# A change to a kernel

A Trainium2 kernel in raw Bass. Each change is traced through the code before it is run; then its result is given, and at the end why.

## The inputs

From the reference program:

~~~python
kernel_name = 'mk_seq_postln_d1_jaxref_r8_9871b7'
_drawn_inputs = setup_inputs
def setup_inputs(seed: int=0):
    np.random.seed(seed)
    _w = jnp.asarray
    def _L0_attn_setup():
        import jax, jax.numpy as jnp
        import numpy as np
        N_LAYER = 12
        N_HEAD = 16
        N_EMBD = 128
        key = jax.random.key(seed)
        k0, k1, k2 = jax.random.split(key, 3)
        B, T, C = (4, 256, N_EMBD)
        inputs_embeds = jax.random.normal(k0, (B, T, C), dtype=jnp.float32)
        Wqkv = jax.random.normal(k1, (N_LAYER, 3 * C, C), dtype=jnp.float32) * 0.0002
        bqkv = jnp.zeros((N_LAYER, 3 * C), dtype=jnp.float32)
        Wproj = jax.random.normal(k2, (N_LAYER, C, C), dtype=jnp.float32) * 0.0002
        bproj = jnp.zeros((N_LAYER, C), dtype=jnp.float32)
        return {'inputs_embeds': inputs_embeds, 'Wqkv': Wqkv, 'bqkv': bqkv, 'Wproj': Wproj, 'bproj': bproj}
    _L0_attn_in = _L0_attn_setup()
    def _L0_ffn_setup():
        import jax, jax.numpy as jnp
        import numpy as np
        DIM = 128
        HIDDEN = 384
        SCALE = 1.0 / 127.0
        def _dequant(w_int, dtype):
            return w_int.astype(dtype) * jnp.asarray(SCALE, dtype)
        key = jax.random.key(seed)
        k_x, k_g, k_u, k_d = jax.random.split(key, 4)
        x = jax.random.normal(k_x, (4, 256, DIM), dtype=jnp.float32)
        w_gate = jax.random.randint(k_g, (HIDDEN, DIM), -127, 128, dtype=jnp.int32)
        w_up = jax.random.randint(k_u, (HIDDEN, DIM), -127, 128, dtype=jnp.int32)
        w_down = jax.random.randint(k_d, (DIM, HIDDEN), -127, 128, dtype=jnp.int32)
        return {'x': x, 'w_gate': w_gate, 'w_up': w_up, 'w_down': w_down}
    _L0_ffn_in = _L0_ffn_setup()
    _d = {'L0_attn_inputs_embeds': _L0_attn_in['inputs_embeds'], 'L0_attn_Wqkv': _L0_attn_in['Wqkv'], 'L0_attn_bqkv': _L0_attn_in['bqkv'], 'L0_attn_Wproj': _L0_attn_in['Wproj'], 'L0_attn_bproj': _L0_attn_in['bproj'], 'L0_ffn_w_gate': _L0_ffn_in['w_gate'], 'L0_ffn_w_up': _L0_ffn_in['w_up'], 'L0_ffn_w_down': _L0_ffn_in['w_down']}
    _x0 = _d['L0_attn_inputs_embeds']
    _d['L0_attn_inputs_embeds'] = jax.random.normal(jax.random.fold_in(jax.random.key(seed), 1), (16, 256, 128), dtype=_x0.dtype)
    del _x0
    return _d
def setup_inputs(seed=0):
    import zlib
    import numpy as np
    out = dict(_drawn_inputs(seed))
    spreads = {'L0_attn_bqkv': (0.0, 0.8), 'L0_attn_bproj': (0.0, 0.1)}
    factors = {'L0_attn_Wqkv': 8.0, 'L0_attn_Wproj': 8.0}
    for name, (base, spread) in spreads.items():
        noise = np.random.default_rng([zlib.crc32(name.encode()), seed]).standard_normal(out[name].shape)
        drawn = base * np.exp(spread * noise) if base else spread * noise
        out[name] = jnp.asarray(drawn.astype(out[name].dtype))
    for name, factor in factors.items():
        out[name] = (out[name] * factor).astype(out[name].dtype)
    return out
~~~

## The kernel

This version passes the check below. Parts that the changes do not touch are left out, as marked.

~~~python
from contextlib import ExitStack
import numpy as np
import concourse.bass as bass
from concourse import mybir
F32 = mybir.dt.float32
F32R = mybir.dt.float32r
I32 = mybir.dt.int32
ALU = mybir.AluOpType
ACT = mybir.ActivationFunctionType
AX_X = mybir.AxisListType.X
P = 128
LAYERS = 12
BATCHES = 16
T = 256
HEADS = 16
HEAD = P // HEADS
QUAD = 32
QUADS = P // QUAD
GROUPS = 4
GB = BATCHES // GROUPS
PAIRS = BATCHES // 2
HIDDEN = 384
HC = HIDDEN // P
TILES = BATCHES * T // P
CT = 4
CHUNKS = TILES // CT
EPS = 1e-5
WARM_START = 6
LOW_LAYER = 2
WHOLE = 2
SPLIT = BATCHES - WHOLE
SPLIT_PAIRS = PAIRS - 1
CENTRE_LAYER = 4
SCALE_ATT = float(np.float32(1.0) / np.sqrt(np.float32(HEAD)))
SCALE_W = float(np.float32(1.0 / 127.0))
WQ, WK, WV, WP = 0, QUADS * P, (QUADS + 1) * P, (QUADS + 2) * P
BQ = (QUADS + 3) * P
BK, BV, BP = BQ + QUAD, BQ + QUAD + P, BQ + QUAD + 2 * P
WCOLS = BP + 1
C_ID, C_PROJ, C_BLK, C_HOT = 0, P, 2 * P, 2 * P + QUAD
C_ONE = C_HOT + GB
C_OWN = C_ONE + 1
CCOLS = C_OWN + 1
S_H, S_B, S_MU, SCOLS = 0, P, 2 * P, 2 * P + 2
def build(nc, x_tok, x_chan, weights, ffn_weights, consts, out):
    x_v = x_tok.rearrange("p (t c) -> p t c", t=TILES)
    out_v = out.rearrange("(n t p) c -> n p t c", p=P, t=CT)
    with ExitStack() as ctx:
        def sb(name, shape, dt=F32):
            return ctx.enter_context(nc.sbuf_tensor(name, shape, dt))
        def sem(name):
            return ctx.enter_context(nc.semaphore(name))
        ps = ctx.enter_context(nc.psum_tensor("ps", [P, 8, 512], F32))
        WARM_BANK = 7
        HALF_BANKS = (slice(0, 4), slice(4, 8))
        GK_BANKS = (2, 3, 0, 1)
        ROWS_BANK = 6
        M_BANKS = (6, 7, 4, 5)
        H_BANKS = (0, 1, 4, 5)
        SHIFT_BANK = 3
        B_WHOLE_BANK = 7
        PAIR_BANKS = (slice(2, 4), slice(6, 8), slice(0, 2), slice(4, 6))
        A_BANKS = (0, 1, 1, 6)
        NUB_FIRST_BANK, NU_ROWS_BANK = 2, 6
        NUB_BANKS = (0, 2, 3, 7)
        Z_FIRST_BANK = 3
        Z_BANK, HT_BANK, DOWN_BANK = 4, 5, 6
        GATE_BANKS, UP_BANKS = (0, 2, 7), (1, 3, 0)
        cst = sb("cst", [P, CCOLS])
        ident = cst[:, C_ID:C_ID + P]
        project = cst[:, C_PROJ:C_PROJ + P]
        blk = cst[:, C_BLK:C_BLK + QUAD]
        one_hot = cst[:, C_HOT:C_HOT + GB]
        own_rows = cst[:, C_OWN:C_OWN + 1]
        xt = sb("xt", [P, TILES, P + 1])
        xchan = sb("xchan", [P, BATCHES * T])
        gram_raw = sb("gram_raw", [P, BATCHES, P + 1])
        gram = sb("gram", [P, BATCHES, P])
        state_hi = sb("state_hi", [P, BATCHES, SCOLS], F32R)
        state_lo = sb("state_lo", [P, BATCHES, SCOLS], F32R)
        state_hi_f = state_hi[:].bitcast(F32)
        state_lo_f = state_lo[:].bitcast(F32)
        state_whole = sb("state_whole", [P, WHOLE, P + 2])
        b_whole = sb("b_whole", [P, WHOLE, P])
        step = sb("step", [P, BATCHES, P])
        step_hi = sb("step_hi", [P, BATCHES, P], F32R)
        step_lo = sb("step_lo", [P, BATCHES, P], F32R)
        step_hi_f = step_hi[:].bitcast(F32)
        s_rows = sb("s_rows", [P, QUADS, 2 * P])
        s_quad_hi = sb("s_quad_hi", [P, 2 * P], F32R)
        s_quad_lo = sb("s_quad_lo", [P, 2 * P], F32R)
        s_hi = sb("s_hi", [P, QUADS, 2 * P], F32R)
        s_lo = sb("s_lo", [P, QUADS, 2 * P], F32R)
        wq_hi = sb("wq_hi", [P, QUADS * P], F32R)
        wq_lo = sb("wq_lo", [P, QUADS * P], F32R)
        gk = sb("gk", [P, BATCHES, P])
        mt = sb("mt", [P, BATCHES, QUAD])
# ... lines 98 to 122 left out
        nu_own = sb("nu_own", [P, GB, P])
        silu_first = sb("silu_first", [P, 1])
        xc = sb("xc", [P, 2, CT * P])
        z = sb("z", [P, 2, CT, P])
        sq = sb("sq", [P, CT, P])
        var1 = sb("var1", [P, CT])
        ve1 = sb("ve1", [P, CT])
        rstd1 = sb("rstd1", [P, CT])
        minus_half = sb("minus_half", [P, CT])
        h1 = sb("h1", [P, 2, CT, P])
        ht_hi = sb("ht_hi", [P, CT * P], F32R)
        ht_lo = sb("ht_lo", [P, CT * P], F32R)
        y = sb("y", [P, CT, P])
        sq2 = sb("sq2", [P, CT, P])
        var2 = sb("var2", [P, CT])
        ve2 = sb("ve2", [P, CT])
        rstd2 = sb("rstd2", [P, CT])
        bsum = gram_raw[:, :, 0:P]
        whole_b_out = ps[:, B_WHOLE_BANK, 2 * P:4 * P].rearrange("p (b c) -> p b c", b=WHOLE)
        o = xchan
        xt_flat = xt[:, :, :].rearrange("p t c -> p (t c)")
        half_cols = HC * CT * P
        sg = xt_flat[:, 0:half_cols].rearrange("p (j t) -> p j t", j=HC)
        hid = xt_flat[:, half_cols:2 * half_cols].rearrange("p (j t) -> p j t", j=HC)
        nu_b = gram
        x_in = [sem(f"x_in{i}") for i in range(PAIRS)]
        x_first = slice(0, 2), slice(2, 4)
        xchan_in = [sem(f"xchan_in{c}") for c in range(CHUNKS)]
        cst_in = sem("cst_in")
        fw_in = sem("fw_in")
        w_in = [sem("w_in0"), sem("w_in1")]
        out_done = sem("out_done")
        warm_set = sem("warm_set")
        zeros_set = sem("zeros_set")
        gram_done = sem("gram_done")
        gram_copied = sem("gram_copied")
        means_ready = sem("means_ready")
# ... lines 160 to 184 left out
        s_done = sem("s_done")
# ... lines 186 to 191 left out
        s_hi_ready = sem("s_hi_ready")
        s_lo_ready = sem("s_lo_ready")
# ... lines 194 to 201 left out
        b_whole_done = sem("b_whole_done")
        b_whole_ready = sem("b_whole_ready")
        u_done = sem("u_done")
        b_hi_ready = sem("b_hi_ready")
# ... lines 206 to 225 left out
        gate_done = sem("gate_done")
        up_done = sem("up_done")
        silu_ready = sem("silu_ready")
        hid_ready = sem("hid_ready")
        down_done = sem("down_done")
        y_ready = sem("y_ready")
        var2_ready = sem("var2_ready")
        ve2_ready = sem("ve2_ready")
        rstd2_ready = sem("rstd2_ready")
        o_ready = sem("o_ready")
        block = ctx.enter_context(nc.Block())
        def group(tile, g):
            return tile[:, GB * g:GB * (g + 1), :]
        def loop(eng, count):
            return nc.Fori(0, count, engines=(eng.engine,), hint_back_edge=True)
        def every_layer(layer):
            for k in range(LAYERS):
                layer(k % 2, lambda per, count, k=k: per * k + count, k == LAYERS - 1, k == 0)
        def split_group(tile, g):
            return tile[:, GB * g:min(GB * (g + 1), SPLIT), :]
        def products(k):
            return ps[:, k, :].rearrange("p (b c) -> p b c", b=GB)
        def one_product(k, b):
            return ps[:, k, P * (b % GB):P * (b % GB + 1)]
        def mu_column(b):
            return means[:, QUAD * (b // GB) + b % GB:QUAD * (b // GB) + b % GB + 1]
        def nu_column(b):
            return nu_part[:, QUAD * (b // GB) + b % GB:QUAD * (b // GB) + b % GB + 1]
        def z_bank(n):
            return Z_FIRST_BANK if isinstance(n, int) and n == 0 else Z_BANK
        def by_group(part):
            return part.rearrange("p (g b) k -> p g k b", b=GB)
        def s_banks(h):
            return ps[:, HALF_BANKS[h], 0:2 * P]
        def n_banks(h):
            return ps[:, HALF_BANKS[h], 2 * P:4 * P]
        def pair_banks(e):
            return PAIR_BANKS[e % len(PAIR_BANKS)]
        halves = (slice(0, CT // 2), slice(CT // 2, CT))
        def down_half(h):
            return ps[:, (DOWN_BANK, HT_BANK)[h], :].rearrange("p (t c) -> p t c", t=CT)[:, halves[h], :]
        @block.sync
        def _(sp):
# ... lines 269 to 277 left out
            sp.dma_start(fw_int[:, :], ffn_weights).then_inc(fw_in, 16)
            for k in range(LAYERS - 2):
                sp.wait_ge(n_done, 2 * k + 2)
                sp.wait_ge(shift_ready, k + 1)
# ... lines 282 to 298 left out
        def _(pool):
# ... lines 300 to 304 left out
            def centre(c, slot):
                pool.wait_ge(xchan_in[c], 16)
                nc.gpsimd.tensor_tensor(
                    xc[:, slot, :].rearrange("p (b t) -> p b t", b=2),
                    xchan[:, bass.ds(c * (CT * P), CT * P)].rearrange("p (b t) -> p b t", b=2),
                    neg_mu0[:, bass.ds(c * 2, 2)].unsqueeze(2).to_broadcast([P, 2, T]), ALU.add).then_inc(xc_ready, 1)
            def layer(s, at, last, first):
                def low_of_wq():
                    pool.wait_ge(wq_hi_ready, at(1, 1))
                    nc.gpsimd.tensor_tensor(wq_lo[:, :], w[:, s, WQ:WQ + QUADS * P], wq_hi[:, :].bitcast(F32),
                                            ALU.subtract).then_inc(wq_lo_ready, 1)
                def split_quad():
                    pool.wait_ge(s_high_half_ready, at(1, 1))
                    nc.gpsimd.tensor_copy(s_quad_hi[:, :], s_rows[:, QUADS - 1, :]).then_inc(s_quad_hi_ready, 1)
                    pool.wait_ge(s_quad_hi_ready, at(1, 1))
                    nc.gpsimd.tensor_tensor(s_quad_lo[:, :], s_rows[:, QUADS - 1, :], s_quad_hi[:, :].bitcast(F32),
                                            ALU.subtract).then_inc(s_quad_lo_ready, 1)
                def sum_of_b(g):
                    nc.gpsimd.tensor_tensor(split_group(bsum, g), split_group(state_hi_f, g)[:, :, S_B:S_B + P],
                                            split_group(state_lo_f, g)[:, :, S_B:S_B + P],
                                            ALU.add).then_inc(bsum_ready, 1)
                def bq_products():
                    pool.wait_ge(m_ready, at(GROUPS, GROUPS))
                    nc.gpsimd.tensor_tensor(bqp[:, :, :], mt[:, :, :],
                                            w[:, s, BQ:BQ + QUAD].unsqueeze(1).to_broadcast([P, BATCHES, QUAD]),
                                            ALU.mult).then_inc(bqp_ready, 1)
                if last:
                    pool.wait_ge(b_lo_ready, at(SPLIT_PAIRS, SPLIT_PAIRS))
                    pool.wait_ge(kdiag_ready, at(1, 1))
                    sum_of_b(0)
                    low_of_wq()
                    bq_products()
                    split_quad()
                    for g in range(1, GROUPS):
                        sum_of_b(g)
                    return
                low_of_wq()
                split_quad()
                bq_products()
                for g in range(GROUPS):
                    pool.wait_ge(step_hi_ready, at(GROUPS, g + 1))
                    nc.gpsimd.tensor_tensor(split_group(step_lo, g), split_group(step, g), split_group(step_hi_f, g),
                                            ALU.subtract).then_inc(step_lo_ready, 1)
                if at(1, 0) == 1:
                    pool.wait_ge(ffn_chain, 2)
                    nc.gpsimd.tensor_tensor(wgu_lo[:, :], fw[:, 0:2 * HIDDEN], wgu_hi[:, :].bitcast(F32),
                                            ALU.subtract).then_inc(ffn_w_ready, 1)
                if at(1, 0) == CENTRE_LAYER:
                    pool.wait_ge(means_ready, 2)
                    centre(0, 0)
                    centre(1, 1)
            every_layer(layer)
            def rstd(n, ve, ve_ready, r, r_ready):
                pool.wait_ge(ve_ready, n + 1)
                nc.gpsimd.tensor_tensor(r[:, :], ve[:, :], minus_half[:, :], ALU.pow).then_inc(r_ready, 1)
            def rstd1_part(n):
                rstd(n, ve1, ve1_ready, rstd1, rstd1_ready)
            def norm2(n):
                rstd(n, ve2, ve2_ready, rstd2, rstd2_ready)
                pool.wait_ge(rstd2_ready, n + 1)
                nc.gpsimd.tensor_tensor(
                    o[:, bass.ds(n * (CT * P), CT * P)].rearrange("p (t c) -> p t c", t=CT), y[:, :, :],
                    rstd2[:, :].unsqueeze(2).to_broadcast([P, CT, P]), ALU.mult).then_inc(o_ready, 1)
            def chunk(c, slot, ahead=4):
                if ahead >= 2:
                    pool.wait_ge(h1_ready, (c + 1) * CT + CT)
                    rstd1_part(c + 2)
                if ahead > 0:
                    norm2(c)
                if ahead >= 4:
                    pool.wait_ge(z_done, c + 3)
                    centre(c + 4, slot)
# ... lines 377 to 390 left out
        def _(act):
            per = TILES // PAIRS
            act.dma_start(xt[:, x_first[1], :], x_v[:, x_first[1], :]).then_inc(x_in[0], 16)
            for i in range(2, PAIRS, 2):
                act.dma_start(xt[:, per * i:per * (i + 1), :], x_v[:, per * i:per * (i + 1), :]).then_inc(x_in[i], 16)
            act.wait_ge(warm_set, 1)
            nc.scalar.activation(silu_first[:, :], warm[:, 0:1], ACT.Silu)
            for pair in range(PAIRS):
                act.wait_ge(gram_done, pair + 1)
                nc.scalar.mul(gram_raw[:, 2 * pair:2 * pair + 2, :],
                              ps[:, pair, 0:2 * (P + 1)].rearrange("p (b c) -> p b c", b=2), 1.0 / T).then_inc(gram_copied, 1)
            def layer(s, at, last, first):
                for g in range(GROUPS):
                    act.wait_ge(gk_done, at(GROUPS, g + 1))
                    nc.scalar.copy(group(gk, g), products(GK_BANKS[g])).then_inc(gk_ready, 1)
                act.wait_ge(w_in[s], at(8, 16 - 8 * s))
                if not first:
                    act.wait_ge(n_done, at(2, 0))
                nc.scalar.copy(wq_hi[:, :], w[:, s, WQ:WQ + QUADS * P]).then_inc(wq_hi_ready, 1)
                act.wait_ge(s_done, at(2, 1))
                nc.scalar.copy(s_rows[:, 0:2, :], s_banks(0)[:, 0:2, :]).then_inc(s_low_half_ready, 1)
                act.wait_ge(s_done, at(2, 2))
                for i in range(0, QUADS, 2):
                    if i and not first:
                        act.wait_ge(b_whole_ready, at(1, 1))
                    nc.scalar.copy(s_hi[:, i:i + 2, :], s_banks(1)[:, i:i + 2, :]).then_inc(s_hi_ready, 1)
                if last:
                    return
                def step_high(g):
                    act.wait_ge(step_ready, at(GROUPS, g + 1))
                    nc.scalar.copy(split_group(step_hi, g), split_group(step, g)).then_inc(step_hi_ready, 1)
                def h_high(g):
                    act.wait_ge(h_done, at(GROUPS, g + 1))
                    split = split_group(state_hi, g)[:, :, S_H:S_H + P]
                    if split.shape[1] < GB:
                        nc.scalar.copy(state_whole[:, :, 0:P], products(H_BANKS[g])[:, GB - WHOLE:, :]).then_inc(h_whole_ready, 1)
                    nc.scalar.copy(split, products(H_BANKS[g])[:, 0:split.shape[1], :]).then_inc(h_hi_ready, 1)
                step_high(0)
                step_high(1)
                step_high(2)
                h_high(0)
                step_high(3)
                h_high(1)
                h_high(2)
                h_high(3)
                for e in range(PAIRS):
                    two = pair_banks(e)
                    act.wait_ge(u_done, at(PAIRS, e + 1))
                    nc.scalar.copy(gram[:, 2 * e:2 * e + 2, :], ps[:, two, 0:P]).then_inc(gram_ready, 1)
                    if e < SPLIT_PAIRS:
                        nc.scalar.copy(state_hi[:, 2 * e:2 * e + 2, S_B:S_B + P], ps[:, two, P:2 * P]).then_inc(b_hi_ready, 1)
                    if first and e == 4:
                        act.wait_ge(fw_in, 16)
                        nc.scalar.copy(fw[:, 0:2 * HIDDEN], fw_int[:, 0:2 * HIDDEN]).then_inc(ffn_chain, 1)
                if first:
                    nc.scalar.mul(fw[:, 2 * HIDDEN:], fw_int[:, 2 * HIDDEN:], SCALE_W).then_inc(wd_scaled, 1)
                    act.wait_ge(ffn_chain, 1)
                    nc.scalar.copy(wgu_hi[:, :], fw[:, 0:2 * HIDDEN]).then_inc(ffn_chain, 1)
            every_layer(layer)
            def nub_copy(g):
                if g == 0:
                    act.wait_ge(nub_done, 2)
                    nc.scalar.copy(nu_b[:, 2:GB, :], products(NUB_BANKS[0])[:, 2:GB, :]).then_inc(nub_ready, 1)
                else:
                    nc.scalar.copy(group(nu_b, g), products(NUB_BANKS[g])).then_inc(nub_ready, 1)
            def norm1(n, slot):
                act.wait_ge(rstd1_ready, n + 1)
                if not isinstance(n, int) or n:
                    act.wait_ge(y_ready, n)
                for t in range(CT):
                    nc.scalar.activation(h1[:, slot, t, :], z[:, slot, t, :], ACT.Copy, scale=rstd1[:, t:t + 1])\
                        .then_inc(h1_ready, 1)
            def ht_copy(n):
                act.wait_ge(ht_done, n + 1)
                nc.scalar.copy(ht_hi[:, :], ps[:, HT_BANK, :]).then_inc(ht_hi_ready, 1)
            def gate(n, j):
                act.wait_ge(gate_done, n * HC + (j + 1))
                nc.scalar.activation(sg[:, j, :], ps[:, GATE_BANKS[j], :], ACT.Silu, scale=SCALE_W).then_inc(silu_ready, 1)
            def chunk(c, slot, last=False):
                gate(c, 0)
                if c == 0:
                    gate(c, 1)
                if not last:
                    norm1(c + 1, 1 - slot)
                if c:
                    gate(c, 1)
                gate(c, 2)
                if not last:
                    ht_copy(c + 1)
            act.wait_ge(nub_done, 1)
            nc.scalar.copy(nu_b[:, 0:2, :], products(NUB_FIRST_BANK)[:, 0:2, :]).then_inc(nub_ready, 1)
            norm1(0, 0)
            ht_copy(0)
            for g in range(GROUPS):
                nub_copy(g)
            for c in range(CHUNKS):
                chunk(c, c % 2, last=c == CHUNKS - 1)
        @block.vector
        def _(dve):
            nc.vector.memset(warm[:, :], 0.0).then_inc(warm_set, 1)
            dve.wait_ge(cst_in, 16)
            nc.vector.tensor_copy(state_hi[:, :, S_B:S_B + P], ident.unsqueeze(1).to_broadcast([P, BATCHES, P])).then_inc(b_set, 1)
            nc.vector.tensor_copy(b_whole[:, :, :], ident.unsqueeze(1).to_broadcast([P, WHOLE, P])).then_inc(b_whole_ready, 1)
            nc.vector.memset(var1[:, :], 0.0).then_inc(hid_ready, HC)
            dve.wait_ge(gram_copied, PAIRS)
            dve.wait_ge(zeros_set, 3)
            nc.vector.tensor_copy(means_by_group, gram_raw[:, :, P].rearrange("p (g b) -> p g b", b=GB).unsqueeze(2)
                                  .to_broadcast([P, GROUPS, 2, GB])).then_inc(mu_ready, PAIRS)
            nc.vector.tensor_copy(mu0[:, :], gram_raw[:, :, P]).then_inc(means_ready, 1)
            nc.vector.tensor_scalar(neg_mu0[:, :], gram_raw[:, :, P], -1.0, None, ALU.mult).then_inc(means_ready, 1)
            dve.wait_ge(mu_ready, PAIRS)
            dve.wait_ge(b_set, 1)
            dve.wait_ge(b_lo_ready, SPLIT_PAIRS)
            def a_part(g):
                dve.wait_ge(a_done, g + 1)
                nc.vector.tensor_tensor(group(a_cent, g), products(A_BANKS[g]),
                                        project.unsqueeze(1).to_broadcast([P, GB, P]), ALU.add).then_inc(a_ready, 1)
            def nu_columns():
                dve.wait_ge(shift_ready, LAYERS)
                nc.vector.tensor_tensor(nu_part[:, :].rearrange("p (g r) -> p g r", r=QUAD)[:, :, 0:GB],
                                        shift[:, :, 0].rearrange("p (g b) -> p g b", b=GB),
                                        mu0[:, :].rearrange("p (g b) -> p g b", b=GB), ALU.add).then_inc(nu_part_ready, 1)
            def layer(s, at, last, first):
# ... lines 514 to 517 left out
                dve.wait_ge(rows_ready, at(1, 1))
                nc.vector.tensor_tensor(kdiag[:, :, :], rows[:, 0:P].unsqueeze(1).to_broadcast([P, GB, P]),
                                        one_hot.unsqueeze(2).to_broadcast([P, GB, P]), ALU.mult).then_inc(kdiag_ready, 1)
                if s == 1 and at(1, 0) == 1:
                    dve.wait_ge(wd_scaled, 1)
                    nc.vector.tensor_reduce(wd_mean[:, :], wd, AX_X, ALU.add).then_inc(wd_summed, 1)
                    dve.wait_ge(wd_summed, 1)
                    nc.vector.tensor_scalar(wd_mean[:, :], wd_mean[:, :], 1.0 / P, None, ALU.mult).then_inc(wd_meaned, 1)
                    dve.wait_ge(wd_meaned, 1)
                    nc.vector.tensor_tensor(wd, wd, wd_mean[:, :].unsqueeze(2).to_broadcast([P, HC, P]),
                                            ALU.subtract).then_inc(ffn_w_ready, 1)
                if at(1, 0) == LOW_LAYER:
                    dve.wait_ge(ffn_w_ready, 2)
                    nc.vector.tensor_reduce(low_most[:, :], wgu_lo[:].bitcast(F32), AX_X, ALU.max,
                                            apply_absolute_value=True).then_inc(low_most_ready, 1)
                if at(1, 0) == LOW_LAYER + 2:
                    dve.wait_ge(low_row_in, 16)
                    nc.vector.tensor_reduce(low_all[:, :], low_row[:, :], AX_X, ALU.max).then_inc(low_all_ready, 1)
                    dve.wait_ge(low_all_ready, 1)
                    nc.vector.tensor_scalar(low_flag[:, :], low_all[:, :], 1.0, None, ALU.min).then_inc(low_flag_ready, 1)
                if at(1, 0) == LAYERS - 2:
                    dve.wait_ge(w_in[1 - s], 16 * LAYERS // 2)
                    nc.vector.tensor_reduce(wp_mean[:, :], w[:, 1 - s, WP:WP + P], AX_X, ALU.add).then_inc(wp_chain, 1)
                    dve.wait_ge(wp_chain, 1)
                    nc.vector.tensor_scalar(wp_mean[:, :], wp_mean[:, :], 1.0 / P, None, ALU.mult).then_inc(wp_chain, 1)
                    dve.wait_ge(wp_chain, 2)
                    nc.vector.tensor_scalar(wp_cent[:, :], w[:, 1 - s, WP:WP + P], wp_mean[:, :], None,
                                            ALU.subtract).then_inc(wp_chain, 1)
                if not last:
                    nc.vector.tensor_copy(by_group(state_hi[:, :, S_MU:SCOLS]), means_by_group).then_inc(mu_hi_set, 1)
                    dve.wait_ge(mu_hi_set, at(1, 1))
                    nc.vector.tensor_tensor(by_group(state_lo[:, :, S_MU:SCOLS]), means_by_group,
                                            by_group(state_hi_f[:, :, S_MU:SCOLS]), ALU.subtract).then_inc(mu_split, 1)
                    nc.vector.tensor_copy(state_whole[:, :, P:P + 2].rearrange("p b k -> p k b"),
                                          means_by_group[:, GROUPS - 1, :, GB - WHOLE:]).then_inc(mu_split, 1)
                def take_blocks(g):
                    dve.wait_ge(m_done, at(GROUPS, g + 1))
                    nc.vector.tensor_tensor(group(mt, g), ps[:, M_BANKS[g], 0:P].rearrange("p (b i) -> p b i", b=GB),
                                            blk.unsqueeze(1).to_broadcast([P, GB, QUAD]), ALU.mult).then_inc(m_ready, 1)
                def take_s():
                    dve.wait_ge(s_done, at(2, 1))
                    nc.vector.tensor_copy(s_rows[:, 2:4, :], s_banks(0)[:, 2:4, :]).then_inc(s_high_half_ready, 1)
                def low_of_s(i):
                    dve.wait_ge(s_hi_ready, at(2, i // 2 + 1))
                    nc.vector.tensor_tensor(s_lo[:, i:i + 2, :], s_banks(1)[:, i:i + 2, :], s_hi[:, i:i + 2, :].bitcast(F32),
                                            ALU.subtract).then_inc(s_lo_ready, 1)
                def add_identity(g):
                    if g % 2 == 0:
                        dve.wait_ge(n_done, at(2, g // 2 + 1))
                    j = g % 2
                    nc.vector.tensor_tensor(group(step, g), n_banks(g // 2)[:, :, P * j:P * (j + 1)],
                                            (project if last else ident).unsqueeze(1).to_broadcast([P, GB, P]),
                                            ALU.add).then_inc(step_ready, 1)
                for g in range(GROUPS):
                    take_blocks(g)
                take_s()
                if not first:
                    dve.wait_ge(b_whole_done, at(1, 0))
                    nc.vector.tensor_copy(b_whole[:, :, :], whole_b_out).then_inc(b_whole_ready, 1)
                low_of_s(0)
                low_of_s(2)
                def bq_sums():
                    dve.wait_ge(bqp_ready, at(1, 1))
                    nc.vector.tensor_reduce(mbq[:, :], bqp[:, :, :], AX_X, ALU.add).then_inc(mbq_ready, 1)
                if last:
                    bq_sums()
                add_identity(0)
                add_identity(1)
                if not last:
                    bq_sums()
                if not last:
                    add_identity(2)
                    add_identity(3)
                def take_shift():
                    dve.wait_ge(shift_done, at(1, 1))
                    nc.vector.tensor_scalar(shift[:, :, 0], ps[:, SHIFT_BANK, 0:BATCHES], w[:, s, BP:BP + 1], None,
                                            ALU.add).then_inc(shift_ready, 1)
                if last:
# ... lines 596 to 599 left out
                    add_identity(3)
                    return
                for g in range(GROUPS):
                    if g == 1:
# ... lines 604 to 627 left out
            def z_part(c, n, slot):
                dve.wait_ge(z_done, n + 1)
                nc.vector.tensor_tensor(
                    z[:, slot].rearrange("p (b t) c -> p b t c", b=2),
                    ps[:, z_bank(n), :].rearrange("p (b t c) -> p b t c", b=2, t=2),
                    nu_b[:, bass.ds(c * 2, 2), :].unsqueeze(2).to_broadcast([P, 2, 2, P]), ALU.add).then_inc(z_ready, 1)
            def var_part(n, tile, ready, y_first, square, var, var_ready, ve, ve_ready):
                dve.wait_ge(ready, n + y_first)
                for t in range(CT):
                    nc.vector.tensor_tensor_reduce(out=square[:, t, :], in0=tile[:, t, :], in1=tile[:, t, :], scale=1.0,
                                                   scalar=0.0, op0=ALU.mult, op1=ALU.add,
                                                   accum_out=var[:, t:t + 1]).then_inc(var_ready, 1)
                dve.wait_ge(var_ready, n * CT + CT)
                nc.vector.tensor_scalar(ve[:, :], var[:, :], 1.0 / P, EPS, ALU.mult, ALU.add).then_inc(ve_ready, 1)
            def var1_part(n, slot):
                var_part(n, z[:, slot], z_ready, 1, sq, var1, var1_ready, ve1, ve1_ready)
            def ht_part(n):
                dve.wait_ge(ht_hi_ready, n + 1)
                nc.vector.tensor_tensor(ht_lo[:, :], ps[:, HT_BANK, :], ht_hi[:, :].bitcast(F32),
                                        ALU.subtract).then_inc(ht_lo_ready, 1)
            def hid_part(n, j):
                dve.wait_ge(silu_ready, n * HC + (j + 1))
                dve.wait_ge(up_done, n * HC + (j + 1))
                nc.vector.scalar_tensor_tensor(hid[:, j, :], ps[:, UP_BANKS[j], :], SCALE_W, sg[:, j, :],
                                               ALU.mult, ALU.mult).then_inc(hid_ready, 1)
            def y_part(n, slot):
                dve.wait_ge(down_done, n + 1)
                dve.wait_ge(o_ready, n + 1)
                nc.vector.tensor_tensor(y[:, :, :], ps[:, DOWN_BANK, :].rearrange("p (t c) -> p t c", t=CT), h1[:, slot],
                                        ALU.add).then_inc(y_ready, 1)
# ... lines 658 to 674 left out
            nc.vector.tensor_tensor(nu_own[:, :, :], products(NU_ROWS_BANK),
                                    one_hot.unsqueeze(2).to_broadcast([P, GB, P]), ALU.mult).then_inc(nu_own_ready, 1)
            a_part(1)
            a_part(2)
# ... lines 679 to 701 left out
            for h in range(2):
                dve.wait_ge(rstd2_ready, CHUNKS + h)
                nc.vector.tensor_tensor(
                    o[:, (CHUNKS - 1) * CT * P:].rearrange("p (t c) -> p t c", t=CT)[:, halves[h], :], y[:, halves[h], :],
                    rstd2[:, halves[h]].unsqueeze(2).to_broadcast([P, CT // 2, P]), ALU.mult).then_inc(o_ready, 1)
        @block.tensor
        def _(pe):
            def three_pass(dst, l_hi, l_lo, r_hi, r_lo):
                nc.tensor.matmul(dst, l_hi, r_hi, start=True, stop=False)
                nc.tensor.matmul(dst, l_hi, r_lo, start=False, stop=False)
                return nc.tensor.matmul(dst, l_lo, r_hi, start=False, stop=True)
            def keep_warm(count):
                for _ in range(count):
                    nc.tensor.matmul(ps[:, WARM_BANK, 0:P], warm[:, :], warm[:, :], start=True, stop=True)
# ... lines 716 to 725 left out
            def shift_stage(s, n):
                pe.wait_ge(mbq_ready, n)
                nc.tensor.matmul(ps[:, SHIFT_BANK, 0:BATCHES], w[:, s, WP:WP + P], mbq[:, :], start=True, stop=True)\
                    .then_inc(shift_done, 1)
            low_part = []
            def low_parts():
                pe.wait_ge(low_flag_ready, 1)
                low_part.append(nc.values_load(low_flag[0:1, 0:1], engines=(pe.engine,), min_val=0, max_val=1))
            def layer(s, at, last_layer, first):
                def gk_stage(g, pairs=(0, 1)):
                    if first:
                        pe.wait_ge(gram_copied, max(2 * g + 2, GK_BANKS[g] + 1))
                    elif 0 in pairs:
                        pe.wait_ge(gram_ready, at(PAIRS, 2 * g + 2) - PAIRS)
                    if g % 2 == 0:
                        pe.wait_ge(b_lo_ready, at(SPLIT_PAIRS, 5 + g))
                    for b in range(GB * g + 2 * pairs[0], GB * g + 2 * pairs[-1] + 2):
                        last = nc.tensor.matmul(one_product(GK_BANKS[g], b), gram_raw[:, b, 0:P] if first else gram[:, b, :],
                                                w[:, s, WK:WK + P], start=True, stop=True)
                    if 1 in pairs:
                        last.then_inc(gk_done, 1)
                def m_means():
                    for i in range(GROUPS):
                        for q in range(QUADS):
                            own, r = slice(QUAD * i, QUAD * (i + 1)), slice(QUAD * q, QUAD * (q + 1))
                            nc.tensor.matmul(ps[r, M_BANKS[i], 0:P], rows[own, P + QUAD * q:P + QUAD * (q + 1)],
                                             kdiag[own, :, r], start=True, stop=False)
                def m_tokens(g):
                    pe.wait_ge(gk_ready, at(GROUPS, g + 1))
                    for q in range(QUADS):
                        r = slice(QUAD * q, QUAD * (q + 1))
                        last = nc.tensor.matmul(ps[r, M_BANKS[g], 0:P], w[:, s, WV + QUAD * q:WV + QUAD * (q + 1)],
                                                gk[:, GB * g:GB * (g + 1), r], start=False, stop=True)
                    last.then_inc(m_done, 1)
                def rows_stage():
                    pe.wait_ge(mu_ready, at(PAIRS, PAIRS))
                    nc.tensor.matmul(ps[:, ROWS_BANK, 0:2 * P], means[:, :], w[:, s, WK:WK + 2 * P], start=True, stop=True)\
                        .then_inc(mean_done, 1)
                def s_stage(h):
                    for j in range(2):
                        pe.wait_ge(m_ready, at(GROUPS, GROUPS if h else j + 1))
                        for i in range(QUADS):
                            r = slice(QUAD * i, QUAD * (i + 1))
                            place = GB * (2 * h + j)
                            last = nc.tensor.matmul(s_banks(h)[:, i, P * j:P * (j + 1)],
                                                    mt[r, place:place + QUADS, :].rearrange("p b i -> p (b i)"),
                                                    wp_cent[r, :] if last_layer else w[r, s, WP:WP + P],
                                                    start=True, stop=True)
                    last.then_inc(s_done, 1)
                def b_whole_stage():
                    pe.wait_ge(b_whole_ready, at(1, 0))
                    for b in range(WHOLE):
                        last = nc.tensor.matmul(whole_b_out[:, b, :], step[:, SPLIT + b, :], b_whole[:, b, :],
                                                start=True, stop=True)
                    last.then_inc(b_whole_done, 1)
                def n_stage(h):
                    if h == 0:
                        pe.wait_ge(s_low_half_ready, at(1, 1))
                        pe.wait_ge(s_high_half_ready, at(1, 1))
                    else:
                        pe.wait_ge(b_whole_ready, at(1, 1))
                        pe.wait_ge(s_lo_ready, at(2, 2))
                        pe.wait_ge(wq_lo_ready, at(1, 1))
                    for i in range(QUADS):
                        quad = slice(P * i, P * (i + 1))
                        f32 = w[:, s, WQ + P * i:WQ + P * (i + 1)]
                        s_parts = (s_hi[:, i, :], s_lo[:, i, :]) if h else (s_quad_hi[:, :], s_quad_lo[:, :])
                        if h or i == QUADS - 1:
                            parts = ((wq_hi[:, quad], s_parts[0]), (wq_lo[:, quad], s_parts[0]), (wq_hi[:, quad], s_parts[1]))
                        else:
                            parts = ((f32, s_rows[:, i, :]),)
                        for p, (left, right) in enumerate(parts):
                            if h == 0 and len(parts) > 1:
                                pe.wait_ge(wq_lo_ready, at(1, 1))
                                pe.wait_ge(s_quad_lo_ready if p == 2 else s_quad_hi_ready, at(1, 1))
                            for k in range(QUADS):
                                r = slice(QUAD * k, QUAD * (k + 1))
                                last = nc.tensor.matmul(n_banks(h)[:, k, :], left[r, :], right[r, :],
                                                        start=i == 0 and p == 0, stop=i == QUADS - 1 and p == len(parts) - 1)
                    last.then_inc(n_done, 1)
                pe.wait_ge(w_in[s], at(8, 16 - 8 * s))
# ... lines 807 to 820 left out
                s_stage(1)
                if not first:
                    b_whole_stage()
                if last_layer:
# ... lines 825 to 827 left out
                if last_layer:
                    return
                for g in range(GROUPS):
                    if g == 2:
                        shift_stage(s, at(1, 1))
                    pe.wait_ge(step_ready, at(GROUPS, 2 * (g // 2) + 2))
                    for b in range(GB * g, GB * (g + 1)):
                        last = nc.tensor.matmul(one_product(H_BANKS[g], b), gram_raw[:, b, 0:P] if first else gram[:, b, :],
                                                step[:, b, :], start=True, stop=True)
                    last.then_inc(h_done, 1)
                pe.wait_ge(mu_split, at(2, 2))
                for e in range(PAIRS):
# ... lines 840 to 847 left out
                    if e >= 4:
                        pe.wait_ge(b_lo_ready, at(SPLIT_PAIRS, SPLIT_PAIRS + e - 3))
                    if e == SPLIT_PAIRS:
                        pe.wait_ge(h_whole_ready, at(1, 1))
                    for k in range(2):
                        b = 2 * e + k
                        if b >= SPLIT:
                            last = nc.tensor.matmul(ps[:, two.start + k, 0:P + 2], step[:, b, :], state_whole[:, b - SPLIT, :],
                                                    start=True, stop=True)
                            continue
                        last = three_pass(ps[:, two.start + k, 0:SCOLS], step_hi[:, b, :], step_lo[:, b, :],
                                          state_hi[:, b, :], state_lo[:, b, :])
                    last.then_inc(u_done, 1)
            every_layer(layer)
            def a_stage(g):
                pe.wait_ge(bsum_ready, g + 1)
                pe.wait_ge(step_ready, GROUPS * (LAYERS - 1) + 2 * (g // 2) + 2)
                if g == GROUPS - 1:
                    pe.wait_ge(b_whole_ready, LAYERS)
                for b in range(GB * g, GB * (g + 1)):
                    left = b_whole[:, b - SPLIT, :] if b >= SPLIT else bsum[:, b, :]
                    last = nc.tensor.matmul(one_product(A_BANKS[g], b), left, step[:, b, :], start=True, stop=True)
                last.then_inc(a_done, 1)
            def nub_first():
                for b in range(2):
                    nc.tensor.matmul(one_product(NUB_FIRST_BANK, b), mu_column(b).to_broadcast([P, P]), step[:, b, :],
                                     start=True, stop=False)
                    last = nc.tensor.matmul(one_product(NUB_FIRST_BANK, b), nu_column(b).to_broadcast([P, P]), project,
                                            start=False, stop=True)
                last.then_inc(nub_done, 1)
            def nu_rows():
                nc.tensor.matmul(products(NU_ROWS_BANK), nu_part[:, :], project.unsqueeze(1).to_broadcast([P, GB, P]),
                                 start=True, stop=False)
                for g in range(GROUPS):
                    r = slice(QUAD * g, QUAD * (g + 1))
                    last = nc.tensor.matmul(ps[r, NU_ROWS_BANK, :].rearrange("p (b c) -> p b c", b=GB), means[:, r],
                                            group(step, g), start=False, stop=True)
                last.then_inc(nu_rows_done, 1)
            def nub_stage():
                pe.wait_ge(nu_own_ready, 1)
                for g in range(GROUPS):
                    r = slice(QUAD * g, QUAD * (g + 1))
                    last = nc.tensor.matmul(products(NUB_BANKS[g]), own_rows[r, :].to_broadcast([QUAD, P]),
                                            nu_own[r, :, :], start=True, stop=True)
                last.then_inc(nub_done, 1)
            def z_stage(c, n, slot):
                pe.wait_ge(xc_ready, n + 1)
                for t in range(CT):
                    last = nc.tensor.matmul(
                        ps[:, z_bank(n), P * t:P * (t + 1)], xc[:, slot, P * t:P * (t + 1)],
                        a_cent[:, bass.ds(c * 2 + t // 2, 1), :].rearrange("p a c -> p (a c)"), start=True, stop=True)
                last.then_inc(z_done, 1)
            def ht_stage(n, slot):
                for t in range(CT):
                    pe.wait_ge(h1_ready, n * CT + (t + 1))
                    last = nc.tensor.transpose(ps[:, HT_BANK, P * t:P * (t + 1)], h1[:, slot, t, :], ident)
                last.then_inc(ht_done, 1)
            def gate_stage(n, j, low):
                for part, bank, done in ((0, GATE_BANKS[j], gate_done), (1, UP_BANKS[j], up_done)):
                    if part == 1 and j == HC - 1:
                        pe.wait_ge(silu_ready, n * HC + 1)
                    elif part == 0 and j == 0:
# ... lines 910 to 918 left out
            def down_stage(n, last_chunk=False):
                pe.wait_ge(y_ready, n + 1)
                def products_of(j, tokens, first=(), final=()):
                    pe.wait_ge(hid_ready, n * HC + (HC + j + 1))
                    for t in tokens:
                        bank = HT_BANK if last_chunk and t >= CT // 2 else DOWN_BANK
                        last = nc.tensor.matmul(ps[:, bank, P * t:P * (t + 1)], hid[:, j, P * t:P * (t + 1)],
                                                wd[:, j, :], start=t in first, stop=t in final)
                    return last
# ... lines 928 to 934 left out
                else:
                    products_of(0, range(CT), first=(0,))
                    products_of(1, range(CT))
                    products_of(2, range(CT), final=(CT - 1,)).then_inc(down_done, 1)
            pe.wait_ge(step_ready, GROUPS * (LAYERS - 1) + 2)
            shift_stage(1, LAYERS)
            a_stage(0)
# ... lines 942 to 944 left out
            z_stage(0, 0, 0)
            pe.wait_ge(step_ready, GROUPS * LAYERS)
            nu_rows()
            a_stage(1)
# ... lines 949 to 974 left out
            def chunks(low):
                if low:
                    pe.wait_ge(nub_ready, 1 + GROUPS)
                    pe.wait_ge(a_ready, GROUPS)
                    with loop(pe, CHUNKS // 2 - 1) as i:
                        for s in range(2):
                            chunk(i * 2 + s, s, low)
                for c in range(CHUNKS - 2 if low else 0, CHUNKS):
                    chunk(c, c % 2, low, CHUNKS - 1 - c)
# ... lines 984 to 987 left out
def lay_out(x, wqkv, bqkv, wproj, bproj, w_gate, w_up, w_down):
    f = np.float32
    wts = np.empty((LAYERS, P, WCOLS), f)
    for r in range(QUADS):
        wts[:, :, WQ + P * r:WQ + P * (r + 1)] = np.tile(wqkv[:, QUAD * r:QUAD * (r + 1)], (1, QUADS, 1))
# ... lines 993 to 1026 left out
def kernel(L0_attn_inputs_embeds, L0_attn_Wqkv, L0_attn_bqkv, L0_attn_Wproj, L0_attn_bproj,
# ... lines 1028 to 1034 left out
    args = [nc.dram_tensor(n, a.shape, mybir.dt.from_np(a.dtype), kind="ExternalInput").ap() for n, a in arrays.items()]
    args.append(nc.dram_tensor("out", (BATCHES * T, P), F32, kind="ExternalOutput").ap())
# ... lines 1037 to 1040 left out
~~~

## The check

Each version is built for the chip and then run in the instruction-level simulator with its race detector on. The run must end, and the outputs must be finite and agree with the reference within bounds. A version can fail by a data race, a semaphore race, a deadlock, NaN or inf, wrong values, a read of memory that it has not written, or a refusal by the build. The simulator fills memory that was never written with NaN and refuses most reads of bytes that still belong to an earlier tile.

## Change 1, to the kernel above

~~~diff
--- before.py
+++ after.py
@@ -58,7 +58,7 @@
         M_BANKS = (6, 7, 4, 5)
         H_BANKS = (0, 1, 4, 5)
         SHIFT_BANK = 3
-        B_WHOLE_BANK = 7
+        B_WHOLE_BANK = 4
         PAIR_BANKS = (slice(2, 4), slice(6, 8), slice(0, 2), slice(4, 6))
         A_BANKS = (0, 1, 1, 6)
         NUB_FIRST_BANK, NU_ROWS_BANK = 2, 6
@@ -411,9 +411,11 @@
                 nc.scalar.copy(s_rows[:, 0:2, :], s_banks(0)[:, 0:2, :]).then_inc(s_low_half_ready, 1)
                 act.wait_ge(s_done, at(2, 2))
                 for i in range(0, QUADS, 2):
-                    if i and not first:
-                        act.wait_ge(b_whole_ready, at(1, 1))
                     nc.scalar.copy(s_hi[:, i:i + 2, :], s_banks(1)[:, i:i + 2, :]).then_inc(s_hi_ready, 1)
+                if not first:
+                    act.wait_ge(s_lo_ready, at(2, 1))
+                    act.wait_ge(b_whole_done, at(1, 0))
+                    nc.scalar.copy(b_whole[:, :, :], whole_b_out).then_inc(b_whole_ready, 1)
                 if last:
                     return
                 def step_high(g):
@@ -571,9 +573,6 @@
                 for g in range(GROUPS):
                     take_blocks(g)
                 take_s()
-                if not first:
-                    dve.wait_ge(b_whole_done, at(1, 0))
-                    nc.vector.tensor_copy(b_whole[:, :, :], whole_b_out).then_inc(b_whole_ready, 1)
                 low_of_s(0)
                 low_of_s(2)
                 def bq_sums():
~~~

### Trace

1. Hunks in order.
 - Hunk 1: `B_WHOLE_BANK` goes from 7 to 4, so `whole_b_out` becomes `ps[:, 4, 256:512]` viewed as two 128-column blocks.
 - Hunk 2 (ScalarE): the `b_whole_ready` wait before the second `s_hi` copy goes. After both copies, for layers 1 to 11, come waits on `s_lo_ready` and `b_whole_done`, then a copy of `whole_b_out` into `b_whole` that increments `b_whole_ready`.
 - Hunk 3 (VectorE): the `b_whole_done` wait and the old copy go.

2. Bank map. `HALF_BANKS[1]` is banks 4 to 7. `s_banks(1)` is columns 0:256 of those banks, and `n_banks(1)` is columns 256:512. The moved output fills `n_banks(1)[:, 0, :]`, in the same bank as `s_banks(1)[:, 0, :]`. No bytes overlap with S, but the bank is shared.

3. Counts. `b_whole_ready` starts with VectorE's identity write (1), then gains one in each of layers 1 to 11, reaching 12. In layer 1, `b_whole_stage` waits `at(1, 0)` = 1 and `n_stage(1)` waits `at(1, 1)` = 2; in layer 6, 6 and 7; in layer 11, 11 and 12. `a_stage(3)` waits `LAYERS` = 12, which is reached. `b_whole_done` is k after layer k's stage, and ScalarE waits `at(1, 0)` = k. The counts agree.

4. Does ScalarE's new `s_lo_ready` wait close a cycle? `at(2, 1)` is 3 in layer 1, 13 in layer 6 and 23 in layer 11. `low_of_s` adds two per layer, and its first call needs only `s_hi_ready` at 2k+1, from ScalarE's first copy, which precedes the wait. `b_whole_done` needs PE only to pass `s_stage(1)` and a value of `b_whole_ready` from the layer before. `n_stage(1)` then waits for the copy. No cycle shows in the printed lines; the lines of `layer` between `pe.wait_ge(w_in[s], ...)` and `s_stage(1)` are left out.

5. Who writes `b_whole`, and in what order? ScalarE writes after `b_whole_done`, which follows PE's reads of the old contents and, through PE's wait for 1, VectorE's identity write. The copy is float32 from PSUM to SBUF on ScalarE, a legal pair. Does `n_stage(1)` overwrite bank 4 before the copy? `pe.wait_ge(b_whole_ready, at(1, 1))` holds it back. ScalarE against VectorE on bank 4: `low_of_s(0)` reads banks 4 and 5, and `act.wait_ge(s_lo_ready, at(2, 1))` puts the new copy after it. The later `low_of_s(2)` reads banks 6 and 7 only.

6. Does PE's write to bank 4 meet the readers of S in bank 4? PE runs `s_stage(1)`, ending in `last.then_inc(s_done, 1)`, then `b_whole_stage()` at once. Its only wait is `pe.wait_ge(b_whole_ready, at(1, 0))`. In layer 1 that asks for 1, met by the identity write before the layers; in layer 6 it asks for 6, met in layer 5. Nothing there names `s_hi_ready` or `s_lo_ready` of the current layer.
 On ScalarE, `act.wait_ge(s_done, at(2, 2))` is met by that same increment (4 in layer 1), and `nc.scalar.copy(s_hi[:, 0:2, :], s_banks(1)[:, 0:2, :])` then reads banks 4 and 5. So the ScalarE read of bank 4, columns 0:256, and the PE write of bank 4, columns 256:512, are released by the same event with no order between them, on all 128 partitions.

7. Could the disjoint columns excuse it? The Trainium skill's PSUM page states that two engines on one bank and quadrant collide even at disjoint columns, and that the hardware neither arbitrates nor stalls. VectorE's `low_of_s(0)` read of bank 4 is also unordered with the PE write: it waits for `s_hi_ready`, and PE waits for neither.

8. The earlier arrangement shows what was lost. With bank 7, the first `s_hi` copy (banks 4, 5) could not meet the write. The second (banks 6, 7) waited for `b_whole_ready`, and `low_of_s(2)` came after both. The move puts the write beside the first copy, and the new waits order only ScalarE's copy of the result, not PE's write.

9. Other places. `start=True` in `b_whole_stage` clears written-bits in bank 4, but S there is finished and `n_stage(1)` begins afresh with `start=i == 0 and p == 0`. Earlier readers of bank 4 as `M_BANKS[2]` are finished by `m_ready` at `GROUPS`, awaited in `s_stage(1)`. Values would be right apart from the collision.

10. Forecast: counts, deadlock, initialisation and operand legality close. The unordered PE write to bank 4 against ScalarE's first `s_hi` copy, from layer 1 on, does not close, with VectorE's `low_of_s(0)` as a second partner. The expected failure is a data race in the form of a PSUM bank conflict.

Verdict before the run: it fails with a data race (chance of passing: 6 in 100).

### Result

The version failed with a data race.

~~~text
PsumBankConflict: PSUM bank conflict (core 0): Activation READ(ps) and the earlier PE WRITE(ps) both use PSUM bank 4, partitions 0-31, and nothing orders them: the earlier instruction is PE instruction #303 and engine Activation is only synchronized with PE instructions through #301.
Prior Instruction I-2644 :  PE Matmult out=[dt.float32@ps_set+2432:[[4096, 128], [1, 128]]] in=[dt.float32@b_whole_set+128:[[256, 128], [1, 128]], dt.float32@step_set+1920:[[2048, 128], [1, 128]]] start_tensor_calc=True stop_tensor_calc=True tile_size=(128, 128) tile_position=(0, 0)  update:S[b_whole_done]++1
Current Instruction I-499 : ACT TensorCopy wait:S[s_done]>=4 out=[dt.float32r@s_hi_set:[[1024, 128], [1, 512]]] in=[dt.float32@ps_set+2048:[[4096, 128], [512, 2], [1, 256]]]  update:S[s_hi_ready]++1
~~~

## Trying a fix

Step 6 found this: PE's `b_whole_done` matmul writes bank 4 beside Activation's `s_hi` copy, released at `s_done` 4. PE must wait for that copy and step 7's `low_of_s(0)`; `s_lo_ready` at `at(2, 1)` covers both and keeps the bank move.

~~~diff
--- before.py
+++ after.py
@@ -774,4 +774,5 @@
                 def b_whole_stage():
                     pe.wait_ge(b_whole_ready, at(1, 0))
+                    pe.wait_ge(s_lo_ready, at(2, 1))
                     for b in range(WHOLE):
                         last = nc.tensor.matmul(whole_b_out[:, b, :], step[:, SPLIT + b, :], b_whole[:, b, :],
~~~

In layer 1 the wait asks for 3, which `low_of_s(0)` supplies after ScalarE's first `s_hi` copy, so both bank 4 readers finish before PE writes. Neither needs `b_whole_done` of that layer, and `s_done` 4 is raised before the wait, so no cycle shows. The later increment by `low_of_s(2)` follows the counted one on VectorE. The remaining risk is a second conflict hidden by the first, in left-out lines; it looks small. Chance of passing: 91 in 100.

The patched version passed the check.

The pass confirms that the added PE wait ends the reported conflict and that no deadlock or wrong value follows; the patched version was not run on a chip. The patch cures the fault: both bank 4 readers finish before the write. It gives up the overlap of `b_whole_stage` with the first split of S and keeps every line of the change. ScalarE's own `s_lo_ready` wait is now implied by `b_whole_done`; its removal was not run.

## Why change 1 failed

The rule comes from the PSUM page of the Trainium skill: two engines may not use one bank and quadrant at once, even at disjoint columns. Before the change, the output's place in bank 7 kept it clear of the first `s_hi` copy, and the `b_whole_ready` wait guarded the second.

A run on a chip would be harmed if the accesses overlapped: the page reports error 1004 and wrong data for the reader. That is not run.

The trace in hindsight. The forecast was right, and step 6 decided it. The result settles ScalarE's read as the pair reported. VectorE's `low_of_s(0)`, named in step 7 as a second partner, is not in the message; the patched version orders it too, but no run tested that pair alone. Step 4 says that lines of `layer` are left out. Step 9's claim that values would be right apart from the collision agrees with the pass of the patched version, which keeps the bank and the columns.

To carry over. When a matmul output moves to another PSUM bank, list the other engines' accesses to that bank in the quadrants that the output touches, and check that the matmul itself, not only the copy of its result, is ordered with them, even where the columns are disjoint.
